# A change to a kernel

A Trainium2 kernel in Tile for eight cores. Each change is traced through the code before it is run; then its result is given, and at the end why.

## The inputs

From the reference program:

~~~python
kernel_name = 'mk_recurrent_d1_jaxref_r2_9564ea'
_drawn_inputs = setup_float32
def setup_float32(seed: int=0):
    np.random.seed(seed)
    _w = jnp.asarray
    def _L0_attn_setup():
        import jax, jax.numpy as jnp
        import numpy as np
        D_MODEL = 1024
        N_HEADS = 16
        HEAD_DIM = D_MODEL // N_HEADS
        SCALE = HEAD_DIM ** (-0.5)
        key = jax.random.key(0)
        ks = jax.random.split(key, 9)
        B, L, D = (4, 2048, D_MODEL)
        s = 1.0 / np.sqrt(D)
        inp = {'x': jax.random.normal(ks[0], (B, L, D), dtype=jnp.float32)}
        inp['Wq'] = jax.random.normal(ks[1], (D, D), dtype=jnp.float32) * s
        inp['bq'] = jnp.zeros((D,), dtype=jnp.float32)
        inp['Wk'] = jax.random.normal(ks[2], (D, D), dtype=jnp.float32) * s
        inp['bk'] = jnp.zeros((D,), dtype=jnp.float32)
        inp['Wv'] = jax.random.normal(ks[3], (D, D), dtype=jnp.float32) * s
        inp['bv'] = jnp.zeros((D,), dtype=jnp.float32)
        inp['Wo'] = jax.random.normal(ks[4], (D, D), dtype=jnp.float32) * s
        inp['bo'] = jnp.zeros((D,), dtype=jnp.float32)
        return inp
    _L0_attn_in = _L0_attn_setup()
    def _L0_ffn_setup():
        import jax, jax.numpy as jnp
        import numpy as np
        E = 8
        K = 2
        CAP = 256
        H = 1024
        F = 4096
        key = jax.random.key(0)
        ks = jax.random.split(key, 6)
        inp = {'hidden_states': jax.random.normal(ks[0], (2, 512, H), jnp.float32), 'router_w': jax.random.normal(ks[1], (E, H), jnp.float32) * (0.01 / np.sqrt(H)), 'w1': jax.random.normal(ks[2], (F, H), jnp.float32) * (1.0 / np.sqrt(H)), 'b1': jax.random.normal(ks[3], (F,), jnp.float32) * 0.01, 'w2': jax.random.normal(ks[4], (H, F), jnp.float32) * (1.0 / np.sqrt(F)), 'b2': jax.random.normal(ks[5], (H,), jnp.float32) * 0.01}
        return inp
    _L0_ffn_in = _L0_ffn_setup()
    _d = {'L0_attn_x': _L0_attn_in['x'], 'L0_attn_Wq': _L0_attn_in['Wq'], 'L0_attn_bq': _L0_attn_in['bq'], 'L0_attn_Wk': _L0_attn_in['Wk'], 'L0_attn_bk': _L0_attn_in['bk'], 'L0_attn_Wv': _L0_attn_in['Wv'], 'L0_attn_bv': _L0_attn_in['bv'], 'L0_attn_Wo': _L0_attn_in['Wo'], 'L0_attn_bo': _L0_attn_in['bo'], 'L0_ffn_router_w': _L0_ffn_in['router_w'], 'L0_ffn_w1': _L0_ffn_in['w1'], 'L0_ffn_b1': _L0_ffn_in['b1'], 'L0_ffn_w2': _L0_ffn_in['w2'], 'L0_ffn_b2': _L0_ffn_in['b2']}
    _x0 = _d['L0_attn_x']
    _d['L0_attn_x'] = jax.random.normal(jax.random.fold_in(jax.random.key(0), 1), (4, 1024, 1024), dtype=_x0.dtype)
    del _x0
    return _d
def setup_float32(seed=0):
    import zlib
    import numpy as np
    out = dict(_drawn_inputs(seed))
    spreads = {'L0_attn_bq': (0.0, 0.432),
     'L0_attn_bk': (0.0, 0.333),
     'L0_attn_bv': (0.0, 0.1),
     'L0_attn_bo': (0.0, 2.0)}
    factors = {'L0_ffn_b1': 8.0, 'L0_ffn_b2': 8.0}
    for name, (base, spread) in spreads.items():
        noise = np.random.default_rng([zlib.crc32(name.encode()), seed]).standard_normal(out[name].shape)
        drawn = base * np.exp(spread * noise) if base else spread * noise
        out[name] = jnp.asarray(drawn.astype(out[name].dtype))
    for name, factor in factors.items():
        out[name] = (out[name] * factor).astype(out[name].dtype)
    return out
def setup_inputs():
    return {k: jnp.asarray(v).astype(jnp.bfloat16) for k, v in setup_float32(0).items()}
~~~

## The kernel

This version passes the check below.

~~~python
import contextlib
import concourse.bass as bass
from concourse import mybir
from concourse.masks import make_identity, make_upper_triangular
ACT = mybir.ActivationFunctionType
ALU = mybir.AluOpType
AX = mybir.AxisListType
BF = mybir.dt.bfloat16
F32 = mybir.dt.float32
U32 = mybir.dt.uint32
I32 = mybir.dt.int32
ALL8 = ("core_a", "core_b", "hbm")
GROUPS = [list(range(8))]
NB = 4
D = 1024
CAP = 256.0
NT = 32
NQ = 4
NG = 2
H = 512
def input_shard_spec():
    return {
        "L0_attn_Wq": (ALL8, None),
        "L0_attn_Wk": (ALL8, None),
        "L0_attn_Wv": (ALL8, None),
        "L0_attn_Wo": ("hbm", None),
        "L0_attn_bq": (ALL8,),
        "L0_attn_bk": (ALL8,),
        "L0_attn_bv": (ALL8,),
        "L0_attn_bo": ("hbm",),
        "L0_ffn_w1": (ALL8, None),
        "L0_ffn_b1": (ALL8,),
        "L0_ffn_w2": (None, ALL8),
        "L0_ffn_b2": ("hbm",),
    }
def kernel(tc, ins, outs):
    nc = tc.nc
    out = outs[0]
    x = ins["L0_attn_x"]
    xrows = x[:, :, :].rearrange("b l d -> (b l) d")
    xhalf = x[:, :, :].rearrange("b l (h d) -> (b l h) d", h=2)
    orows = out[:, :, :].rearrange("b l d -> (b l) d")
    pid_s = nc.sync.partition_id()
    kvd = nc.dram_tensor("kvd", [NB * D, 128], BF)
    TT = nc.vector.tensor_tensor
    TS = nc.vector.tensor_scalar
    STT = nc.vector.scalar_tensor_tensor
    COPY = nc.vector.tensor_copy
    MM = nc.tensor.matmul
    def after(inst, dep):
        tc.add_manual_dep(inst.ins, dep.ins.name, mybir.DependencyInfo(
            mybir.DependencyClass.Sync, mybir.DependencyReason.DATA), reason="pace")
        return inst
    with (
        tc.sbuf_pool(name="const", bufs=1) as cp,
        tc.sbuf_pool(name="big", bufs=1) as bp,
        tc.sbuf_pool(name="work", bufs=2) as wp,
        tc.psum_pool(name="ps", bufs=2) as pp,
        contextlib.ExitStack() as early,
        contextlib.ExitStack() as late,
        tc.manual_schedule(engines={mybir.EngineType.PE, mybir.EngineType.DVE,
                                    mybir.EngineType.Activation, mybir.EngineType.Pool}),
    ):
        ep = early.enter_context(tc.sbuf_pool(name="early", bufs=1))
        pid_v = nc.vector.partition_id()
        rwn = ep.tile([8, D], BF, name="rwn")
        nc.scalar.dma_start(out=rwn[:], in_=ins["L0_ffn_router_w"][:, :])
        wnat = {n: ep.tile([128, D], BF, name="n_" + n) for n in ("Wk", "Wv", "Wq")}
        nc.scalar.dma_start(out=wnat["Wk"][:], in_=ins["L0_attn_Wk"][:, :])
        xs = ep.tile([128, NB, D], BF, name="xs")
        for b in range(NB):
            nc.sync.dma_start(out=xs[:, b, :], in_=x[b, bass.ds(pid_s * 128, 128), :])
        nc.sync.dma_start(out=wnat["Wv"][:], in_=ins["L0_attn_Wv"][:, :])
        bias_b = cp.tile([128, 7], BF, name="bias_b")
        for i, n in enumerate(("bq", "bk", "bv")):
            nc.sync.dma_start(out=bias_b[:, i:i + 1], in_=ins["L0_attn_" + n][:].rearrange("(p o) -> p o", o=1))
        nc.sync.dma_start(
            out=bias_b[:, 3:7], in_=ins["L0_ffn_b1"][:].rearrange("(t p) -> p t", p=128),
            allow_slow_non_contiguous=True)
        w1n = ep.tile([128, 4, D], BF, name="w1n")
        w2n = ep.tile([128, 8, 512], BF, name="w2n")
        won = ep.tile([128, 4, D], BF, name="won")
        bob = cp.tile([128, H], BF, name="bob")
        b2b = cp.tile([128, H], BF, name="b2b")
        ident = cp.tile([128, 128], BF, name="ident")
        make_identity(nc, ident[:])
        ones = cp.tile([128, 128], BF, name="ones")
        nc.vector.memset(ones[:], 1.0)
        triu = ep.tile([128, 128], BF, name="triu")
        make_upper_triangular(nc, triu[:])
        trim = ep.tile([128, 128], BF, name="trim")
        nc.gpsimd.tensor_tensor(out=trim[:], in0=triu[:], in1=ones[:], op=ALU.subtract)
        iota = ep.tile([128, 128], BF, name="iota")
        nc.gpsimd.iota(iota[:], [[1, 128]], base=0, channel_multiplier=0, allow_small_or_imprecise_dtypes=True)
        iota8 = cp.tile([128, 8], F32, name="iota8")
        nc.gpsimd.iota(iota8[:], [[1, 8]], base=0, channel_multiplier=0, allow_small_or_imprecise_dtypes=True)
        iotp = cp.tile([128, 1], F32, name="iotp")
        nc.gpsimd.iota(iotp[:], [[0, 1]], base=0, channel_multiplier=1, allow_small_or_imprecise_dtypes=True)
        iott = ep.tile([128, NT], F32, name="iott")
        nc.gpsimd.iota(iott[:], [[1, NT]], base=0, channel_multiplier=0, allow_small_or_imprecise_dtypes=True)
        iotL = ep.tile([128, 4, 16], BF, name="iotL")
        nc.gpsimd.iota(iotL[:], [[0, 4], [1, 16]], base=1, channel_multiplier=0, allow_small_or_imprecise_dtypes=True)
        iotc = cp.tile([128, 4, 2], F32, name="iotc")
        nc.gpsimd.iota(iotc[:], [[0, 4], [1, 2]], base=0, channel_multiplier=0, allow_small_or_imprecise_dtypes=True)
        mhalf = cp.tile([128, 1], F32, name="mhalf")
        nc.vector.memset(mhalf[:], -0.5)
        onesf = cp.tile([128, H], BF, name="onesf")
        nc.vector.memset(onesf[:], 1.0)
        segm = ep.tile([128, 16, NT], BF, name="segm")
        nc.gpsimd.memset(segm[:], 1.0)
        nc.gpsimd.memset(segm[:, :, 0:1], 0.0)
        def blocks(ap, n=8):
            return [ap[:, k * 128:(k + 1) * 128] for k in range(n)]
        def evac(dst, src, eng):
            if eng == "A":
                return nc.scalar.copy(dst, src)
            if eng == "V":
                return COPY(out=dst, in_=src)
            n = dst.shape[1] // 2
            nc.scalar.copy(dst[:, :n], src[:, :n])
            return COPY(out=dst[:, n:], in_=src[:, n:])
        def transposed(srcs):
            ps = pp.tile([128, 8, 128], BF, name="tps", bufs=2)
            for j, s in enumerate(srcs):
                nc.tensor.transpose(ps[:, j, :], s, ident[:])
            return ps
        def transpose8(dst, srcs, eng):
            return evac(dst, transposed(srcs)[:], eng)
        fillers = []
        def fill(n=1):
            for _ in range(min(n, len(fillers))):
                fillers.pop(0)()
        def ln_part(xt, h, st6=None):
            if st6 is None:
                st6 = wp.tile([128, 2, 6], F32, name="st6")
            nc.vector.bn_stats(out=st6[:, h, :], in_=xt[:, h * 512:(h + 1) * 512])
            return st6
        def ln_stats(xt, stat, rstd, st6=None):
            if st6 is None:
                st6 = ln_part(xt, 0)
            ln_part(xt, 1, st6)
            nc.vector.bn_aggr(out=stat, in_=st6[:])
            TS(out=rstd, in0=stat[:, 1:2], scalar1=1e-5, scalar2=None, op0=ALU.add)
        def ln_rstd(rstd):
            nc.gpsimd.tensor_tensor(out=rstd, in0=rstd, in1=mhalf[:], op=ALU.pow)
        def ln_apply(xt, stat, rstd):
            xn = wp.tile([128, D], BF, name="xn")
            TS(out=xn[:], in0=xt, scalar1=stat[:, 0:1], scalar2=rstd, op0=ALU.subtract, op1=ALU.mult)
            return xn
        def exchange(dst, src, stream, **kw):
            with tc.collective(replica_groups=GROUPS, shared_outs=[dst], shared_ins=[],
                               sems=1, stream=stream) as cc:
                (recv,) = cc.sems
                inc = cc.remote_dma_broadcast_einops(dst, src, remote_sem=recv, **kw)
                return cc.wait_inc(recv, inc, acquire=[dst], acquire_for_writing=[])
        wT = {}
        def make_wT(n, eng):
            wT[n] = cp.tile([128, 8, 128], BF, name="T_" + n)
            return transpose8(wT[n][:], blocks(wnat[n]), eng)
        stat = ep.tile([128, NB, 2], F32, name="stat")
        rstd = ep.tile([128, NB], F32, name="rstd")
        lps = pp.tile([128, NB + 1, 8], F32, name="sm", bufs=1)
        rT = {}
        xnb = {}
        xT = {}
        def raw_T(b, eng):
            rT[b] = ep.tile([128, 8, 128], BF, name="rT", bufs=2)
            transpose8(rT[b][:], blocks(xs[:, b, :]), eng)
        def logits(b):
            for k in range(8):
                MM(lps[:, b, :], lhsT=rT[b][:, k, :], rhs=rwT[:, k, :], start=(k == 0), stop=(k == 7))
        def normalize(b):
            xnb[b] = ln_apply(xs[:, b, :], stat[:, b, :], rstd[:, b:b + 1])
        def xn_T(xn, eng):
            xo = wp.tile([128, 8, 128], BF, name="xo", bufs=3)
            return xo, transpose8(xo[:], blocks(xn), eng)
        def send_x(b, xo):
            xT[b] = bp.tile([128, 8, 8, 128], BF, name=f"xT{b}", tag="xT", bufs=4)
            exchange(xT[b][:], xo[:], "x", repeat="R p k t -> S p R k t")
        def own_stats(b, st6=None):
            ln_stats(xs[:, b, :], stat[:, b, :], rstd[:, b:b + 1], st6)
        own_stats(0)
        ln_rstd(rstd[:, 0:1])
        part = ln_part(xs[:, 1, :], 0)
        rwT = ep.tile([128, 8, 8], BF, name="rwT")
        rps = pp.tile([128, 8, 8], BF, name="tps", bufs=2)
        for k in range(8):
            nc.tensor.transpose(rps[:, k, :], rwn[:, k * 128:(k + 1) * 128], ident[:8, :8])
        nc.scalar.copy(rwT[:], rps[:])
        raw_T(0, "A")
        for k in range(8):
            MM(lps[:, NB, :], lhsT=ones[:], rhs=rwT[:, k, :], start=(k == 0), stop=(k == 7))
        raw_T(1, "A")
        normalize(0)
        own_stats(1, part)
        xo, _ = xn_T(xnb[0], "AV")
        send_x(0, xo)
        logits(0)
        ln_rstd(rstd[:, 1:2])
        own_stats(2)
        raw_T(2, "A")
        logits(1)
        ln_rstd(rstd[:, 2:3])
        own_stats(3)
        raw_T(3, "A")
        logits(2)
        ln_rstd(rstd[:, 3:4])
        normalize(1)
        logits(3)
        lraw = ep.tile([128, NB + 1, 8], F32, name="lraw")
        COPY(out=lraw[:], in_=lps[:])
        lg = ep.tile([128, NB, 8], F32, name="lg")
        top = ep.tile([128, NB, 8], F32, name="top")
        idx = ep.tile([128, NB, 8], U32, name="idx")
        pay = ep.tile([128, NB, 4], F32, name="pay")
        ex4 = ep.tile([128, NB, 8], F32, name="ex4")
        se = ep.tile([128, NB], F32, name="se")
        TT(out=lg[:], in0=lraw[:, NB:NB + 1, :].to_broadcast([128, NB, 8]),
           in1=stat[:, :, 0:1].to_broadcast([128, NB, 8]), op=ALU.mult)
        TT(out=lg[:], in0=lraw[:, 0:NB, :], in1=lg[:], op=ALU.subtract)
        TT(out=lg[:], in0=lg[:], in1=rstd[:].unsqueeze(2).to_broadcast([128, NB, 8]), op=ALU.mult)
        xo, _ = xn_T(xnb[1], "A")
        for b in range(NB):
            nc.vector.max(out=top[:, b, :], in_=lg[:, b, :])
        TT(out=ex4[:], in0=top[:], in1=top[:, :, 0:1].to_broadcast([128, NB, 8]), op=ALU.subtract)
        nc.scalar.activation(ex4[:], ex4[:], ACT.Exp)
        make_wT("Wk", "A")
        make_wT("Wv", "A")
        for b in range(NB):
            nc.vector.max_index(out=idx[:, b, :], in_max=top[:, b, :], in_values=lg[:, b, :])
        COPY(out=pay[:, :, 0:2], in_=idx[:, :, 0:2])
        nc.vector.tensor_reduce(out=se[:], in_=ex4[:], axis=AX.X, op=ALU.add)
        nc.vector.reciprocal(out=se[:], in_=se[:])
        TT(out=pay[:, :, 2:4], in0=ex4[:, :, 0:2], in1=se[:].unsqueeze(2).to_broadcast([128, NB, 2]), op=ALU.mult)
        pall = ep.tile([128, 8, NB, 4], F32, name="pall")
        exchange(pall[:], pay[:], "r", repeat="R p b v -> S p R b v")
        send_x(1, xo)
        bias = cp.tile([128, 7], F32, name="bias")
        COPY(out=bias[:], in_=bias_b[:])
        carry = cp.tile([128, NB], F32, name="carry")
        phk = {}
        kvs = {}
        def proj(w, xt, half):
            ps = pp.tile([128, 512], F32, name="mm", bufs=3)
            for k in range(8):
                MM(ps[:], lhsT=wT[w][:, k, :], rhs=xt[:, half * 4:half * 4 + 4, k, :],
                   start=(k == 0), stop=(k == 7))
            return ps
        def phi(ps, col, tag="ph"):
            ex = wp.tile([128, 512], BF, name="phe")
            nc.scalar.activation(ex[:], ps[:], ACT.Exp, bias=bias[:, col:col + 1])
            re = wp.tile([128, 512], BF, name="phr")
            act = nc.scalar.activation(re[:], ps[:], ACT.Relu, bias=bias[:, col:col + 1])
            ph = wp.tile([128, 512], BF, name=tag)
            STT(out=ph[:], in0=ex[:], scalar=1.0, in1=re[:], op0=ALU.min, op1=ALU.add)
            return ph, act
        psk = {}
        def k_proj(b, half):
            psk[b, half] = proj("Wk", xT[b], half)
        def k_phi(b, half):
            phk[b, half], act = phi(psk[b, half], 1)
            return act
        def k_half(b, half):
            k_proj(b, half)
            return k_phi(b, half)
        def v_half(b, half):
            v_proj(b, half)
            v_sum(b, half)
        psv = {}
        def v_proj(b, half):
            psv[b, half] = proj("Wv", xT[b], half)
        def v_sum(b, half, between=None):
            kv = ep.tile([128, H], F32, name="kv", bufs=2)
            STT(out=kv[:], in0=psv[b, half][:], scalar=bias[:, 2:3], in1=phk[b, half][:], op0=ALU.add, op1=ALU.mult,
                accum_out=carry[:, b:b + 1] if half == 0 else None)
            kvs[b, half] = ep.tile([128, H], BF, name="kvs", bufs=2)
            if between:
                between()
            nc.vector.tensor_tensor_scan(
                out=kvs[b, half][:], data0=onesf[:], data1=kv[:],
                initial=(0.0 if half == 0 else carry[:, b:b + 1]), op0=ALU.mult, op1=ALU.add)
        def kv_store(b, half):
            ps = pp.tile([128, 4, 128], BF, name="kps", bufs=1)
            for j in range(4):
                nc.tensor.transpose(ps[:, j, :], kvs[b, half][:, j * 128:(j + 1) * 128], ident[:])
            kvt = ep.tile([128, 4, 128], BF, name="kvt", bufs=2)
            nc.scalar.copy(kvt[:], ps[:])
            r0 = b * D + half * H
            nc.sync.dma_start(out=kvd[r0:r0 + H, :].rearrange("(j p) c -> p j c", p=128), in_=kvt[:])
        pe = ep.tile([128, 4, NT], F32, name="pe")
        COPY(out=pe[:].rearrange("p v (b r) -> p v b r", r=8), in_=pall[:].rearrange("p r b v -> p v b r"))
        oh = ep.tile([128, 16, NT], BF, name="oh")
        for j in range(2):
            TT(out=oh[:, j * 8:(j + 1) * 8, :], in0=iota8[:].unsqueeze(2).to_broadcast([128, 8, NT]),
               in1=pe[:, j, :].unsqueeze(1).to_broadcast([128, 8, NT]), op=ALU.is_equal)
        run = ep.tile([128, 16, NT], BF, name="run")
        nc.vector.tensor_tensor_scan(
            out=run[:].rearrange("p a t -> p (a t)"), data0=segm[:].rearrange("p a t -> p (a t)"),
            data1=oh[:].rearrange("p a t -> p (a t)"), initial=0.0, op0=ALU.mult, op1=ALU.add)
        ev1 = k_half(0, 0)
        for ft in range(4):
            after(nc.sync.dma_start(out=w1n[:, ft, :], in_=ins["L0_ffn_w1"][ft * 128:(ft + 1) * 128, :]), ev1)
        after(nc.sync.dma_start(out=wnat["Wq"][:], in_=ins["L0_attn_Wq"][:, :]), ev1)
        pos = pp.tile([128, 16, NT], F32, name="sm", bufs=1)
        MM(pos[:], lhsT=trim[:], rhs=oh[:], start=True, stop=False)
        MM(pos[:], lhsT=ones[:], rhs=run[:], start=False, stop=False)
        MM(pos[:, 8:16, :], lhsT=ones[:], rhs=run[:, 0:8, NT - 1:NT].to_broadcast([128, 8, NT]),
           start=False, stop=True)
        kp = ep.tile([128, 16, NT], BF, name="kp")
        STT(out=kp[:], in0=pos[:], scalar=CAP, in1=oh[:], op0=ALU.is_le, op1=ALU.mult)
        kj = ep.tile([128, 2, NT], F32, name="kj")
        nc.vector.tensor_reduce(
            out=kj[:], in_=kp[:].rearrange("p (j e) t -> p j t e", j=2), axis=AX.X, op=ALU.add)
        kept = ep.tile([128, NT], BF, name="kept")
        TT(out=kept[:], in0=kj[:, 0, :], in1=kj[:, 1, :], op=ALU.max)
        krun = ep.tile([128, NT], BF, name="krun")
        nc.vector.tensor_tensor_scan(
            out=krun[:], data0=onesf[:, :NT], data1=kept[:], initial=0.0, op0=ALU.mult, op1=ALU.add)
        v_proj(0, 0)
        pk = pp.tile([128, 2, NT], F32, name="sm", bufs=1)
        MM(pk[:, 0, :], lhsT=trim[:], rhs=kept[:], start=True, stop=False)
        MM(pk[:, 0, :], lhsT=ones[:], rhs=krun[:], start=False, stop=True)
        MM(pk[:, 1, :], lhsT=ones[:], rhs=kept[:], start=True, stop=True)
        si = ep.tile([128, 3, NT], I32, name="si")
        STT(out=si[:, 0, :], in0=pk[:, 0, :], scalar=127.0, in1=kept[:], op0=ALU.add, op1=ALU.mult)
        TS(out=si[:, 1, :], in0=si[:, 0, :], scalar1=127, scalar2=None, op0=ALU.bitwise_and)
        TS(out=si[:, 2, :], in0=si[:, 0, :], scalar1=7, scalar2=None, op0=ALU.arith_shift_right)
        def mine(ap):
            return ap.rearrange("p (b r) -> p b r", r=8)[:, :, bass.ds(pid_v, 1)]
        hif = ep.tile([128, NB, 1], F32, name="hif")
        COPY(out=hif[:], in_=mine(si[:, 1, :]))
        lof = ep.tile([128, NB, 1], F32, name="lof")
        COPY(out=lof[:], in_=mine(si[:, 2, :]))
        til = ep.tile([128, NB, 1], F32, name="til")
        TS(out=til[:], in0=mine(iott[:]), scalar1=1.0, scalar2=None, op0=ALU.add)
        pj = ep.tile([128, 2, NT], F32, name="pj")
        TT(out=pj[:], in0=kj[:], in1=pe[:, 2:4, :], op=ALU.mult)
        ptok = ep.tile([128, NB, 1], F32, name="ptok")
        TT(out=ptok[:], in0=mine(pj[:, 0, :]), in1=mine(pj[:, 1, :]), op=ALU.add)
        rhsB = ep.tile([128, NB, 3, 16], BF, name="rhsB")
        ohl = ep.tile([128, NB, 16], BF, name="ohl")
        TT(out=ohl[:], in0=iotL[:], in1=lof[:].to_broadcast([128, NB, 16]), op=ALU.is_equal)
        TS(out=rhsB[:, :, 0, :], in0=ohl[:], scalar1=iotp[:, 0:1], scalar2=None, op0=ALU.mult)
        TT(out=rhsB[:, :, 1, :], in0=ohl[:], in1=til[:].to_broadcast([128, NB, 16]), op=ALU.mult)
        TT(out=rhsB[:, :, 2, :], in0=ohl[:], in1=ptok[:].to_broadcast([128, NB, 16]), op=ALU.mult)
        ohh = ep.tile([128, NB, 128], BF, name="ohh")
        for b in range(NB):
            TS(out=ohh[:, b, :], in0=iota[:], scalar1=hif[:, b, 0:1], scalar2=None, op0=ALU.is_equal)
        fl = ep.tile([128, 2, NT], F32, name="fl")
        STT(out=fl[:, 0, :], in0=pk[:, 1, :], scalar=0.0, in1=iott[:], op0=ALU.is_gt, op1=ALU.mult)
        TS(out=fl[:, 1, :], in0=pk[:, 1, :], scalar1=128.0, scalar2=64.0, op0=ALU.is_ge, op1=ALU.mult)
        k_proj(0, 1)
        pl = pp.tile([128, 48], F32, name="sm", bufs=1)
        for b in range(NB):
            MM(pl[:], lhsT=ohh[:, b, :], rhs=rhsB[:, b, :, :], start=(b == 0), stop=(b == NB - 1))
        slo = ep.tile([128, 48], BF, name="slo")
        ev = COPY(out=slo[:], in_=pl[:])
        for i in range(4):
            after(nc.sync.dma_start(out=w2n[:, 2 * i:2 * i + 2, :], in_=ins["L0_ffn_w2"][i * 256:(i + 1) * 256, :].rearrange(
                "(t p) f -> p t f", p=128)), ev)
        sla = ep.tile([128, 8, 48], BF, name="sla")
        exchange(sla[:], slo[:], "r", repeat="R p v -> S p R v")
        w1T = cp.tile([128, 4, 8, 128], BF, name="w1T")
        w2T = cp.tile([128, 4, D], BF, name="w2T")
        woT = cp.tile([128, 8, H], BF, name="woT")
        def fill_w1(ft):
            fillers.append(lambda: transpose8(w1T[:, ft, :, :], blocks(w1n[:, ft, :]), "AV"[ft % 2]))
        def fill_wo(et):
            fillers.append(lambda: transpose8(woT[:, :, et * 128:(et + 1) * 128], blocks(won[:, et, :]), "V"))
        def fill_w2(hh):
            def go():
                ps = transposed([w2n[:, 2 * hh + j, ft * 128:(ft + 1) * 128] for ft in range(4) for j in range(2)])
                COPY(out=w2T[:, :, hh * 256:(hh + 1) * 256], in_=ps[:].rearrange("p (f j) h -> p f (j h)", j=2))
            fillers.append(go)
        for ft in range(4):
            fill_w1(ft)
        fillers.append(lambda: make_wT("Wq", "A"))
        for hh in range(4):
            fill_w2(hh)
        for et in range(4):
            fill_wo(et)
        normalize(2)
        xo2, _ = xn_T(xnb[2], "A")
        v_sum(0, 0)
        k_phi(0, 1)
        v_proj(0, 1)
        kv_store(0, 0)
        k_proj(1, 0)
        sl = ep.tile([128, 3, 16], F32, name="sl")
        nc.vector.tensor_reduce(out=sl[:].rearrange("p v s -> p (v s)"),
                                in_=sla[:].rearrange("p r v -> p v r"), axis=AX.X, op=ALU.add)
        tokf = ep.tile([128, 16], F32, name="tokf")
        STT(out=tokf[:], in0=sl[:, 1, :], scalar=128.0, in1=sl[:, 0, :], op0=ALU.mult, op1=ALU.add)
        tokc = ep.tile([128, 16], F32, name="tokc")
        TS(out=tokc[:], in0=tokf[:], scalar1=-128.0, scalar2=0.0, op0=ALU.add, op1=ALU.max)
        own = ep.tile([128, NG, 1], U32, name="own")
        COPY(out=own[:], in_=tokc[:].rearrange("p (g r) -> p g r", g=NG)[:, :, bass.ds(pid_v, 1)])
        xg = [ep.tile([128, D], BF, name=f"xg{g}") for g in range(NG)]
        gat = []
        for g in range(NG):
            gat.append(nc.gpsimd.indirect_dma_start(
                out=xg[g][:], out_offset=None, in_=xrows,
                in_offset=bass.IndirectOffsetOnAxis(ap=own[:, g, :], axis=0)))
        ix2 = ep.tile([128, 16, 2], F32, name="ix2")
        STT(out=ix2[:], in0=tokc[:].unsqueeze(2).to_broadcast([128, 16, 2]), scalar=2.0,
            in1=iotc[:, 0:1, :].to_broadcast([128, 16, 2]), op0=ALU.mult, op1=ALU.add)
        own2 = cp.tile([128, NQ, 1], U32, name="own2")
        COPY(out=own2[:], in_=ix2[:].rearrange("p (q j) c -> p q (j c)", q=NQ)[:, :, bass.ds(pid_v, 1)])
        hp2 = ep.tile([128, 16, 2], F32, name="hp2")
        TS(out=hp2[:], in0=sl[:, 2, :].unsqueeze(2).to_broadcast([128, 16, 2]),
           scalar1=0.5, scalar2=None, op0=ALU.mult)
        hp = cp.tile([128, NQ, 1], F32, name="hp")
        COPY(out=hp[:], in_=hp2[:].rearrange("p (q j) c -> p q (j c)", q=NQ)[:, :, bass.ds(pid_v, 1)])
        tok = cp.tile([128, 16], U32, name="tok")
        COPY(out=tok[:], in_=tokc[:])
        toks = cp.tile([128, 16], U32, name="toks")
        tk2 = ep.tile([128, 16], F32, name="tk2")
        TS(out=tk2[:], in0=sl[:, 1, :], scalar1=0.5, scalar2=32768.0, op0=ALU.is_lt, op1=ALU.mult)
        STT(out=toks[:], in0=tokf[:], scalar=-128.0, in1=tk2[:], op0=ALU.add, op1=ALU.add)
        TT(out=fl[:, 1, :], in0=fl[:, 1, :], in1=iott[:], op=ALU.add)
        flm = ep.tile([128, 2], F32, name="flm")
        nc.vector.tensor_reduce(out=flm[:, 0:1], in_=fl[:, 0, :], axis=AX.X, op=ALU.max)
        nc.vector.tensor_reduce(out=flm[:, 1:2], in_=fl[:, 1, :], axis=AX.X, op=ALU.min)
        fli = cp.tile([128, 2], I32, name="fli")
        ev = COPY(out=fli[:], in_=flm[:])
        after(nc.sync.dma_start(out=won[:], in_=ins["L0_attn_Wo"][:, :].rearrange("(t p) d -> p t d", p=128)), ev)
        after(nc.sync.dma_start(out=bob[:], in_=ins["L0_attn_bo"][:].partition_broadcast(128)), ev)
        after(nc.sync.dma_start(out=b2b[:], in_=ins["L0_ffn_b2"][:].partition_broadcast(128)), ev)
        v_sum(0, 1)
        k_phi(1, 0)
        fill()
        v_proj(1, 0)
        kv_store(0, 1)
        gstat = cp.tile([128, NG, 2], F32, name="gstat")
        grstd = cp.tile([128, NG], F32, name="grstd")
        gT = {}
        xng = {}
        def g_stats(g):
            ln_stats(xg[g][:], gstat[:, g, :], grstd[:, g:g + 1])
            ln_rstd(grstd[:, g:g + 1])
        def g_apply(g):
            xng[g] = ln_apply(xg[g][:], gstat[:, g, :], grstd[:, g:g + 1])
        def send_g(g, xo):
            gT[g] = bp.tile([128, 8, 8, 128], BF, name=f"gT{g}", tag="xT", bufs=4)
            exchange(gT[g][:], xo[:], "x", repeat="R p k t -> S p R k t")
        fill()
        k_proj(1, 1)
        g_stats(0)
        v_sum(1, 0, lambda: g_apply(0))
        xo, ev = xn_T(xng[0], "AV")
        send_g(0, xo)
        send_x(2, xo2)
        k_phi(1, 1)
        v_proj(1, 1)
        kv_store(1, 0)
        fill(2)
        g_stats(1)
        v_sum(1, 1, lambda: g_apply(1))
        normalize(3)
        xo3, ev = xn_T(xnb[3], "A")
        send_x(3, xo3)
        xog1, _ = xn_T(xng[1], "V")
        send_g(1, xog1)
        fill()
        kv_store(1, 1)
        fill(4)
        first = nc.sync.value_load(fli[0:1, 1:2], min_val=0, max_val=127)
        copies = iter(range(NT - 1, -1, -1))
        def copy_tile(dep):
            t = next(copies, None)
            if t is not None:
                after(nc.sync.dma_start(
                    out=orows[t * 128:(t + 1) * 128, :], in_=xrows[t * 128:(t + 1) * 128, :], cond=(first <= t)), dep)
        kvg, pq, ctr, hT, s2 = {}, {}, {}, {}, {}
        def gather_kv(g):
            kvg[g] = lp.tile([128, 8, 128], BF, name="kvg", bufs=2)
            for r in range(8):
                nc.gpsimd.indirect_dma_start(
                    out=kvg[g][:, r, :], out_offset=None, in_=kvd[:, :],
                    in_offset=bass.IndirectOffsetOnAxis(ap=tok[:, g * 8 + r:g * 8 + r + 1], axis=0))
        def gather_x(q):
            nc.gpsimd.indirect_dma_start(
                out=xf[q][:], out_offset=None, in_=xhalf,
                in_offset=bass.IndirectOffsetOnAxis(ap=own2[:, q, :], axis=0))
        def q_proj(g):
            pq[g] = [phi(proj("Wq", gT[g], half), 0, "pq")[0] for half in range(2)]
        def context(g):
            kps = pp.tile([128, 8, 128], BF, name="tps", bufs=2)
            for r in range(8):
                nc.tensor.transpose(kps[:, r, :], kvg[g][:, r, :], ident[:])
            ctx = lp.tile([128, 4, 2, 2, 128], BF, name="ctx")
            for half in range(2):
                STT(out=ctx[:, :, 0, half, :], in0=kps[:, half * 4:half * 4 + 4, :], scalar=0.125,
                    in1=pq[g][half][:].rearrange("p (r t) -> p r t", t=128), op0=ALU.mult, op1=ALU.mult)
            COPY(out=ctx[:, :, 1, :, :], in_=ctx[:, :, 0, :, :])
            ctr[g] = lp.tile([128, 8, 2, 128], BF, name="ctr", bufs=2)
            exchange(ctr[g][:], ctx[:].rearrange("p j c h t -> p (j c) h t"), "c",
                     rearrange="R p S h t -> S p R h t")
        def ffn1(q, then={}):
            if q:
                hT[q] = lp.tile([128, 4, H], BF, name="hT", bufs=1) if q % 2 else hT[0]
            for ft in range(4):
                ps = pp.tile([128, 512], F32, name="mm", bufs=3)
                for k in range(8):
                    MM(ps[:], lhsT=w1T[:, ft, k, :], rhs=gT[q // 2][:, (q % 2) * 4:(q % 2) * 4 + 4, k, :],
                       start=(k == 0), stop=(k == 7))
                act = nc.scalar.activation(hT[q][:, ft, :], ps[:], ACT.Gelu, bias=bias[:, 3 + ft:4 + ft])
                copy_tile(act)
                fill()
                then.get(ft, lambda: None)()
        def ffn2(q, then={}):
            yt = lp.tile([128, 8, H], BF, name="yt", bufs=2)
            for i in range(8):
                j, c = divmod(i, 2)
                ps = pp.tile([128, 512], F32, name="mm", bufs=3)
                for ft in range(4):
                    MM(ps[:], lhsT=hT[q][:, ft, j * 128:(j + 1) * 128], rhs=w2T[:, ft, c * H:c * H + H],
                       start=(ft == 0), stop=(ft == 3))
                ev = nc.scalar.copy(yt[:, i, :], ps[:])
                copy_tile(ev)
                then.get(i, lambda: None)()
            yr[q] = lp.tile([128, 8, H], BF, name="yr", bufs=2)
            exchange(yr[q][:], yt[:], "y", rearrange="R p S e -> S p R e")
        def out_proj(q):
            sps = pp.tile([128, H], F32, name="sps", bufs=1)
            for r in range(8):
                MM(sps[:], lhsT=ctr[q // 2][:, r, q % 2, :], rhs=woT[:, r, :], start=(r == 0), stop=(r == 7))
            s2[q] = lp.tile([128, H], F32, name="s2", bufs=2)
            TT(out=s2[q][:], in0=sps[:], in1=bob[:], op=ALU.add)
            TS(out=s2[q][:], in0=s2[q][:], scalar1=hp[:, q, 0:1], scalar2=None, op0=ALU.mult)
        def finish_sum(q):
            y = yr[q]
            fin[q] = lp.tile([128, H], F32, name="f")
            if q == NQ - 1:
                ps = pp.tile([128, 512], F32, name="mm", bufs=3)
                for r in range(8):
                    MM(ps[:], lhsT=ident[:], rhs=y[:, r, :], start=(r == 0), stop=(r == 7))
                TT(out=fin[q][:], in0=ps[:], in1=b2b[:], op=ALU.add)
                return
            TT(out=y[:, 0:4, :], in0=y[:, 0:4, :], in1=y[:, 4:8, :], op=ALU.add)
            TT(out=y[:, 0:2, :], in0=y[:, 0:2, :], in1=y[:, 2:4, :], op=ALU.add)
            TT(out=fin[q][:], in0=y[:, 0, :], in1=y[:, 1, :], op=ALU.add)
            TT(out=fin[q][:], in0=fin[q][:], in1=b2b[:], op=ALU.add)
        def finish(q):
            f = fin[q]
            th = lp.tile([128, H], F32, name="th")
            nc.scalar.activation(th[:], f[:], ACT.Tanh, scale=hp[:, q, 0:1])
            TT(out=f[:], in0=f[:], in1=s2[q][:], op=ALU.mult)
            STT(out=f[:], in0=th[:], scalar=1.0, in1=f[:], op0=ALU.add, op1=ALU.mult)
            res = lp.tile([128, H], BF, name="res", bufs=1)
            TT(out=res[:], in0=f[:], in1=xf[q][:], op=ALU.add)
            og[q] = lp.tile([128, 8, H], BF, name="og", bufs=2)
            exchange(og[q][:], res[:], "o", repeat="R p e -> S p R e")
        def scatter(q):
            for j in range(4):
                sc = nc.gpsimd.indirect_dma_start(
                    out=orows, out_offset=bass.IndirectOffsetOnAxis(
                        ap=toks[:, q * 4 + j:q * 4 + j + 1], axis=0),
                    in_=og[q][:, 2 * j:2 * j + 2, :].rearrange("p c e -> p (c e)"), in_offset=None,
                    bounds_check=NB * D - 1, oob_is_err=False)
                tc.declare_no_dep(sc.ins, group="scatter", reason="distinct rows")
                tc.add_to_no_dep_group("scatter", sc.ins)
        hT[0] = cp.tile([128, 4, H], BF, name="hT0")
        q_proj(0)
        ffn1(0)
        k_half(2, 0)
        v_half(2, 0)
        fill(99)
        kv_store(2, 0)
        last = nc.values_load(fli[0:1, 0:1], min_val=0, max_val=NT - 1,
                              skip_runtime_bounds_check_because="a tile index from a max over 0..31")
        def kv_half(b, half):
            k_half(b, half)
            v_half(b, half)
            kv_store(b, half)
        with tc.If(last >= 20):
            kv_half(2, 1)
            with tc.If(last >= 24):
                kv_half(3, 0)
                with tc.If(last >= 28):
                    kv_half(3, 1)
        early.close()
        lp = late.enter_context(tc.sbuf_pool(name="late", bufs=1, reuse_waits="tile"))
        xf = [lp.tile([128, H], BF, name=f"xf{q}") for q in range(NQ)]
        yr, fin, og = {}, {}, {}
        gather_kv(0)
        for q in range(NQ):
            gather_x(q)
        ffn2(0)
        context(0)
        q_proj(1)
        gather_kv(1)
        ffn1(1, {1: lambda: out_proj(0), 2: lambda: finish_sum(0)})
        context(1)
        ffn2(1, {2: lambda: finish(0)})
        out_proj(1)
        ffn1(2, {2: lambda: finish_sum(1)})
        out_proj(2)
        ffn2(2, {2: lambda: finish(1)})
        scatter(0)
        scatter(1)
        out_proj(3)
        ffn1(3, {2: lambda: finish_sum(2)})
        ffn2(3, {2: lambda: finish(2)})
        scatter(2)
        finish_sum(3)
        finish(3)
        scatter(3)
~~~

## The check

Each version is built for the chip and then run in the instruction-level simulator with its race detector on. The run must end, and the outputs must be finite and agree with the reference within bounds. A version can fail by a data race, a semaphore race, a deadlock, NaN or inf, wrong values, a read of memory that it has not written, or a refusal by the build. The simulator fills memory that was never written with NaN and refuses most reads of bytes that still belong to an earlier tile. Tile gives a tile its slot at its first write; tiles of one tag take their slots in the order in which the code first writes them, while other ready work may be reordered; a deadlock over slots is found when the kernel is built.

## Change 1, to the kernel above

~~~diff
--- before.py
+++ after.py
@@ -172,7 +172,7 @@
         def normalize(b):
             xnb[b] = ln_apply(xs[:, b, :], stat[:, b, :], rstd[:, b:b + 1])
         def xn_T(xn, eng):
-            xo = wp.tile([128, 8, 128], BF, name="xo", bufs=3)
+            xo = wp.tile([128, 8, 128], BF, name="xo", bufs=4)
             return xo, transpose8(xo[:], blocks(xn), eng)
         def send_x(b, xo):
             xT[b] = bp.tile([128, 8, 8, 128], BF, name=f"xT{b}", tag="xT", bufs=4)
@@ -234,6 +234,15 @@
         TT(out=pay[:, :, 2:4], in0=ex4[:, :, 0:2], in1=se[:].unsqueeze(2).to_broadcast([128, NB, 2]), op=ALU.mult)
         pall = ep.tile([128, 8, NB, 4], F32, name="pall")
         exchange(pall[:], pay[:], "r", repeat="R p b v -> S p R b v")
+        def mine(ap):
+            return ap.rearrange("p (b r) -> p b r", r=8)[:, :, bass.ds(pid_v, 1)]
+        vals = ep.tile([128, NB, 7], BF, name="vals")
+        COPY(out=vals[:, :, 0:1], in_=iotp[:].unsqueeze(1).to_broadcast([128, NB, 1]))
+        TS(out=vals[:, :, 1:2], in0=mine(iott[:]), scalar1=1.0, scalar2=None, op0=ALU.add)
+        COPY(out=vals[:, :, 3:4], in_=stat[:, :, 0:1])
+        COPY(out=vals[:, :, 5:6], in_=rstd[:].unsqueeze(2))
+        TT(out=vals[:, :, 4:5], in0=stat[:, :, 0:1], in1=vals[:, :, 3:4], op=ALU.subtract)
+        TT(out=vals[:, :, 6:7], in0=rstd[:].unsqueeze(2), in1=vals[:, :, 5:6], op=ALU.subtract)
         send_x(1, xo)
         bias = cp.tile([128, 7], F32, name="bias")
         COPY(out=bias[:], in_=bias_b[:])
@@ -325,24 +334,18 @@
         STT(out=si[:, 0, :], in0=pk[:, 0, :], scalar=127.0, in1=kept[:], op0=ALU.add, op1=ALU.mult)
         TS(out=si[:, 1, :], in0=si[:, 0, :], scalar1=127, scalar2=None, op0=ALU.bitwise_and)
         TS(out=si[:, 2, :], in0=si[:, 0, :], scalar1=7, scalar2=None, op0=ALU.arith_shift_right)
-        def mine(ap):
-            return ap.rearrange("p (b r) -> p b r", r=8)[:, :, bass.ds(pid_v, 1)]
         hif = ep.tile([128, NB, 1], F32, name="hif")
         COPY(out=hif[:], in_=mine(si[:, 1, :]))
         lof = ep.tile([128, NB, 1], F32, name="lof")
         COPY(out=lof[:], in_=mine(si[:, 2, :]))
-        til = ep.tile([128, NB, 1], F32, name="til")
-        TS(out=til[:], in0=mine(iott[:]), scalar1=1.0, scalar2=None, op0=ALU.add)
         pj = ep.tile([128, 2, NT], F32, name="pj")
         TT(out=pj[:], in0=kj[:], in1=pe[:, 2:4, :], op=ALU.mult)
-        ptok = ep.tile([128, NB, 1], F32, name="ptok")
-        TT(out=ptok[:], in0=mine(pj[:, 0, :]), in1=mine(pj[:, 1, :]), op=ALU.add)
-        rhsB = ep.tile([128, NB, 3, 16], BF, name="rhsB")
+        TT(out=vals[:, :, 2:3], in0=mine(pj[:, 0, :]), in1=mine(pj[:, 1, :]), op=ALU.add)
         ohl = ep.tile([128, NB, 16], BF, name="ohl")
         TT(out=ohl[:], in0=iotL[:], in1=lof[:].to_broadcast([128, NB, 16]), op=ALU.is_equal)
-        TS(out=rhsB[:, :, 0, :], in0=ohl[:], scalar1=iotp[:, 0:1], scalar2=None, op0=ALU.mult)
-        TT(out=rhsB[:, :, 1, :], in0=ohl[:], in1=til[:].to_broadcast([128, NB, 16]), op=ALU.mult)
-        TT(out=rhsB[:, :, 2, :], in0=ohl[:], in1=ptok[:].to_broadcast([128, NB, 16]), op=ALU.mult)
+        rhsB = ep.tile([128, NB, 7, 16], BF, name="rhsB")
+        TT(out=rhsB[:], in0=ohl[:].unsqueeze(2).to_broadcast([128, NB, 7, 16]),
+           in1=vals[:].unsqueeze(3).to_broadcast([128, NB, 7, 16]), op=ALU.mult)
         ohh = ep.tile([128, NB, 128], BF, name="ohh")
         for b in range(NB):
             TS(out=ohh[:, b, :], in0=iota[:], scalar1=hif[:, b, 0:1], scalar2=None, op0=ALU.is_equal)
@@ -350,15 +353,15 @@
         STT(out=fl[:, 0, :], in0=pk[:, 1, :], scalar=0.0, in1=iott[:], op0=ALU.is_gt, op1=ALU.mult)
         TS(out=fl[:, 1, :], in0=pk[:, 1, :], scalar1=128.0, scalar2=64.0, op0=ALU.is_ge, op1=ALU.mult)
         k_proj(0, 1)
-        pl = pp.tile([128, 48], F32, name="sm", bufs=1)
+        pl = pp.tile([128, 112], F32, name="sm", bufs=1)
         for b in range(NB):
-            MM(pl[:], lhsT=ohh[:, b, :], rhs=rhsB[:, b, :, :], start=(b == 0), stop=(b == NB - 1))
-        slo = ep.tile([128, 48], BF, name="slo")
+            MM(pl[:], lhsT=ohh[:, b, :], rhs=rhsB[:, b, :, :].rearrange("p v s -> p (v s)"), start=(b == 0), stop=(b == NB - 1))
+        slo = ep.tile([128, 112], BF, name="slo")
         ev = COPY(out=slo[:], in_=pl[:])
         for i in range(4):
             after(nc.sync.dma_start(out=w2n[:, 2 * i:2 * i + 2, :], in_=ins["L0_ffn_w2"][i * 256:(i + 1) * 256, :].rearrange(
                 "(t p) f -> p t f", p=128)), ev)
-        sla = ep.tile([128, 8, 48], BF, name="sla")
+        sla = ep.tile([128, 8, 112], BF, name="sla")
         exchange(sla[:], slo[:], "r", repeat="R p v -> S p R v")
         w1T = cp.tile([128, 4, 8, 128], BF, name="w1T")
         w2T = cp.tile([128, 4, D], BF, name="w2T")
@@ -386,9 +389,11 @@
         v_proj(0, 1)
         kv_store(0, 0)
         k_proj(1, 0)
-        sl = ep.tile([128, 3, 16], F32, name="sl")
-        nc.vector.tensor_reduce(out=sl[:].rearrange("p v s -> p (v s)"),
-                                in_=sla[:].rearrange("p r v -> p v r"), axis=AX.X, op=ALU.add)
+        sl = ep.tile([128, 7, 16], F32, name="sl")
+        def merge(a, b):
+            nc.vector.tensor_reduce(out=sl[:, a:b, :].rearrange("p v s -> p (v s)"),
+                                    in_=sla[:, :, a * 16:b * 16].rearrange("p r v -> p v r"), axis=AX.X, op=ALU.add)
+        merge(0, 3)
         tokf = ep.tile([128, 16], F32, name="tokf")
         STT(out=tokf[:], in0=sl[:, 1, :], scalar=128.0, in1=sl[:, 0, :], op0=ALU.mult, op1=ALU.add)
         tokc = ep.tile([128, 16], F32, name="tokc")
@@ -401,6 +406,13 @@
             gat.append(nc.gpsimd.indirect_dma_start(
                 out=xg[g][:], out_offset=None, in_=xrows,
                 in_offset=bass.IndirectOffsetOnAxis(ap=own[:, g, :], axis=0)))
+        merge(3, 7)
+        gst2 = ep.tile([128, 2, 16], F32, name="gst2")
+        slv = sl[:, 3:7, :].rearrange("p (k h) s -> p k h s", h=2)
+        TT(out=gst2[:], in0=slv[:, :, 0, :], in1=slv[:, :, 1, :], op=ALU.add)
+        gst = ep.tile([128, 2, NG, 1], F32, name="gst")
+        for k in range(2):
+            COPY(out=gst[:, k, :, :], in_=gst2[:, k, :].rearrange("p (g r) -> p g r", g=NG)[:, :, bass.ds(pid_v, 1)])
         ix2 = ep.tile([128, 16, 2], F32, name="ix2")
         STT(out=ix2[:], in0=tokc[:].unsqueeze(2).to_broadcast([128, 16, 2]), scalar=2.0,
             in1=iotc[:, 0:1, :].to_broadcast([128, 16, 2]), op0=ALU.mult, op1=ALU.add)
@@ -423,47 +435,42 @@
         nc.vector.tensor_reduce(out=flm[:, 1:2], in_=fl[:, 1, :], axis=AX.X, op=ALU.min)
         fli = cp.tile([128, 2], I32, name="fli")
         ev = COPY(out=fli[:], in_=flm[:])
-        after(nc.sync.dma_start(out=won[:], in_=ins["L0_attn_Wo"][:, :].rearrange("(t p) d -> p t d", p=128)), ev)
-        after(nc.sync.dma_start(out=bob[:], in_=ins["L0_attn_bo"][:].partition_broadcast(128)), ev)
-        after(nc.sync.dma_start(out=b2b[:], in_=ins["L0_ffn_b2"][:].partition_broadcast(128)), ev)
         v_sum(0, 1)
         k_phi(1, 0)
         fill()
         v_proj(1, 0)
         kv_store(0, 1)
-        gstat = cp.tile([128, NG, 2], F32, name="gstat")
-        grstd = cp.tile([128, NG], F32, name="grstd")
         gT = {}
         xng = {}
-        def g_stats(g):
-            ln_stats(xg[g][:], gstat[:, g, :], grstd[:, g:g + 1])
-            ln_rstd(grstd[:, g:g + 1])
         def g_apply(g):
-            xng[g] = ln_apply(xg[g][:], gstat[:, g, :], grstd[:, g:g + 1])
+            xng[g] = ln_apply(xg[g][:], gst[:, 0, g, :], gst[:, 1, g, :])
         def send_g(g, xo):
             gT[g] = bp.tile([128, 8, 8, 128], BF, name=f"gT{g}", tag="xT", bufs=4)
             exchange(gT[g][:], xo[:], "x", repeat="R p k t -> S p R k t")
         fill()
         k_proj(1, 1)
-        g_stats(0)
-        v_sum(1, 0, lambda: g_apply(0))
+        g_apply(0)
         xo, ev = xn_T(xng[0], "AV")
         send_g(0, xo)
-        send_x(2, xo2)
+        after(nc.sync.dma_start(out=won[:], in_=ins["L0_attn_Wo"][:, :].rearrange("(t p) d -> p t d", p=128)), ev)
+        after(nc.sync.dma_start(out=bob[:], in_=ins["L0_attn_bo"][:].partition_broadcast(128)), ev)
+        after(nc.sync.dma_start(out=b2b[:], in_=ins["L0_ffn_b2"][:].partition_broadcast(128)), ev)
+        v_sum(1, 0)
         k_phi(1, 1)
         v_proj(1, 1)
         kv_store(1, 0)
+        fill()
+        g_apply(1)
+        xog1, _ = xn_T(xng[1], "V")
+        normalize(3)
+        xo3, _ = xn_T(xnb[3], "A")
+        v_sum(1, 1)
+        send_x(2, xo2)
+        send_x(3, xo3)
+        send_g(1, xog1)
+        fill(4)
+        kv_store(1, 1)
         fill(2)
-        g_stats(1)
-        v_sum(1, 1, lambda: g_apply(1))
-        normalize(3)
-        xo3, ev = xn_T(xnb[3], "A")
-        send_x(3, xo3)
-        xog1, _ = xn_T(xng[1], "V")
-        send_g(1, xog1)
-        fill()
-        kv_store(1, 1)
-        fill(4)
         first = nc.sync.value_load(fli[0:1, 1:2], min_val=0, max_val=127)
         copies = iter(range(NT - 1, -1, -1))
         def copy_tile(dep):
@@ -525,7 +532,7 @@
             sps = pp.tile([128, H], F32, name="sps", bufs=1)
             for r in range(8):
                 MM(sps[:], lhsT=ctr[q // 2][:, r, q % 2, :], rhs=woT[:, r, :], start=(r == 0), stop=(r == 7))
-            s2[q] = lp.tile([128, H], F32, name="s2", bufs=2)
+            s2[q] = lp.tile([128, H], F32, name="s2", bufs=3)
             TT(out=s2[q][:], in0=sps[:], in1=bob[:], op=ALU.add)
             TS(out=s2[q][:], in0=s2[q][:], scalar1=hp[:, q, 0:1], scalar2=None, op0=ALU.mult)
         def finish_sum(q):
@@ -587,21 +594,23 @@
         for q in range(NQ):
             gather_x(q)
         ffn2(0)
+        gather_kv(1)
+        ffn1(1)
         context(0)
         q_proj(1)
-        gather_kv(1)
-        ffn1(1, {1: lambda: out_proj(0), 2: lambda: finish_sum(0)})
+        ffn2(1, {2: lambda: finish_sum(0)})
         context(1)
-        ffn2(1, {2: lambda: finish(0)})
+        out_proj(0)
+        ffn1(2, {0: lambda: finish(0), 2: lambda: finish_sum(1)})
         out_proj(1)
-        ffn1(2, {2: lambda: finish_sum(1)})
         out_proj(2)
-        ffn2(2, {2: lambda: finish(1)})
+        finish(1)
+        ffn2(2)
         scatter(0)
+        out_proj(3)
+        ffn1(3, {2: lambda: finish_sum(2), 3: lambda: finish(2)})
         scatter(1)
-        out_proj(3)
-        ffn1(3, {2: lambda: finish_sum(2)})
-        ffn2(3, {2: lambda: finish(2)})
+        ffn2(3)
         scatter(2)
         finish_sum(3)
         finish(3)
~~~

### Trace

1. Hunks in order.
 - `xo` goes from 3 to 4 buffers.
 - `mine` moves up, and `vals` [128,4,7] BF is filled with partition, tile+1, mean hi/lo and rstd hi/lo.
 - `til` and `ptok` go. `rhsB` becomes [128,4,7,16], written by one product.
 - `pl`, `slo` and `sla` widen from 48 to 112 columns.
 - `sl` becomes [128,7,16], merged in two parts, then `gst2` and `gst`.
 - `gstat`, `grstd` and `g_stats` go. The `won`, `bob` and `b2b` loads move, and `send_x(2)` and the fills are reordered.
 - `s2` goes to 3 buffers. The late sequence is reordered.

2. Who writes the sources of `vals`? `iotp` and `iott` come from Pool iotas, and `pid_v` is set at the top. `stat` and `rstd` for all four b are complete before `lg` reads them, hence before `vals`. Column 4 reads column 3 and column 6 reads column 5, each written just above, and tile tracking supplies the waits. Column 2 is written after `pj`, before `rhsB`. All seven columns have a writer.

3. Operand shapes of the product: `ohl` becomes [128,4,1,16] and `vals` [128,4,7,1], both broadcast to [128,4,7,16]. That is three free dimensions per operand; the Trainium skill gives tensor_tensor three 3-D patterns, partitions being counted apart from the element steps. It fits without merging. Each operand is SBUF, starting at partition 0.

4. Values. Partition ≤127 and tile+1 ≤32 are exact in bf16. The probability was rounded to bf16 in the old product too. Does bf16 spoil mean and rstd? hi = bf16(v) and lo = bf16(v − hi) leave about 2^-17 relative error. Each slot has one token in the one-hot product, so PSUM holds the bf16 value, `slo` stores it exactly, and seven of eight cores contribute zero to `merge`. `gst2` adds hi and lo in F32, so the error is far below that of the bf16 `xn`.

5. Indices. Column v of `pl` occupies 16v..16v+15. `merge(0,3)` reads 0..47 and `merge(3,7)` reads 48..111. `slv` splits columns 3..6 as k=0 (3,4: mean) and k=1 (5,6: rstd). `gst` takes slot g*8+pid, as `own` does, on the same partition. The gathered row is (tile)*128+p, and `xs` on core r holds rows r*128.. of batch b, which is tile b*8+r. So the statistics belong to the gathered token. `gst[:, 0, g, :]` is [128,1], and `stat[:, 0:1]` in `ln_apply` is legal on it.

6. Empty slots: mean and rstd are 0, so `xn` is 0 where it used to be row 0 normalised. `toks` for them is −128 + 32768 = 32640, above 4095, so the scatter drops them. Nothing divides by that rstd, so the values stay finite.

7. PSUM: `pl` is 448 bytes in one bank. Tag "sm" has one buffer; `fl`'s two reads of `pk` precede `pl`'s first matmul in the code. The group has start at b=0, stop at b=3, and no neighbour in the bank.

8. `xo` slots. The order is xo0(0), xo1(1), xo2(2), g0(3), g1(0), xo3(1). When g1 is written, xo0 has long been sent; when xo3 is written, xo1 has been sent. `xo2` stays unsent through both and keeps slot 2. `xn` has two slots and each is transposed before its second successor.

9. Tag "xT": first writes are xT0, xT1, gT0, xT2, xT3, gT1. xT3 takes xT0's slot, last read by `v_proj(0, 1)`, earlier. gT1 takes xT1's, last read by `v_proj(1, 1)`, also earlier. Nothing waits on a later reader.

10. "mm" with three buffers: at `k_proj(1, 1)`, psv(1,0) and psk(1,1) are live. `v_sum(1, 0)` and `k_phi(1, 1)` precede `v_proj(1, 1)`. The inserted `g_apply(0)` needs only the gather and `gst`, neither depending on `v_sum(1, 0)`. No cycle.

11. Moved loads: `ev` is now the COPY from "AV" evac, issued before. Fill counts are 1+1+1+4+2 = 9 of 13, so w1, Wq and w2 are done before `q_proj(0)`. The four `wo` fillers run in `ffn1(0)`, after the `won` load. `bob` and `b2b` are read only late.

12. The removed `g_stats` had a Pool pow; its wait leaves with it. `mhalf` still serves `ln_rstd`.

13. Late slots.
 - `s2`: 0, 1, 2 allocated in turn. `finish(0)` precedes `out_proj(1)`, and s2[3] reuses s2[0]'s slot.
 - "f", one buffer: sum0, finish0, sum1, finish1, sum2, finish2, sum3, finish3.
 - `yr`: yr[2] needs `finish_sum(0)` (in `ffn2(1)`), and yr[3] needs `finish_sum(1)` (in `ffn1(2)`); both earlier.
 - `og`: og[2] at ft 3 of `ffn1(3)` needs `scatter(0)`, issued before. og[3] needs `scatter(1)`, also before.
 - "pq": `context(0)` reads both halves before `q_proj(1)`. `kvg` has two slots.
 - `hT[0]`: `ffn2(0)` precedes `ffn1(2)`. `hT` odd: `ffn2(1)` precedes `ffn1(3)`.
 
14. Is a scatter overtaken by a tile copy? Copies number 4+8+4+8+4 = 28 by the end of `ffn1(2)`, and the last four fall in `ffn2(2)`. `scatter(0)` follows in program order, and both name `orows`, so the tracker orders them. Only scatters are exempted, among themselves.

15. Space in bytes per partition, 32-byte padding.
 - const: 448 small + 512 + 3072 + 6144 + 24576 + 4096 = 38848.
 - big: 65536.
 - work: 128 + 4096 + 8192 + 8192 = 20608.
 - late: xf 4096, kvg 4096, ctx 4096, ctr 8192, hT 4096, yt 16384, yr 16384, s2 6144, f and th 4096, res 1024, og 16384 = 84992.
 
 The total is 209984 against about 212,800 usable, leaving about 2,800. The early phase is near 190 KiB. It fits, though hidden builder allocations are not printed.

16. Weighing: no race, slot cycle, missing writer or index slip was found. The narrowest place is the late space total, closed by the margin of about 2,800 bytes. The riskiest new access is the late rewrite of `xo` while `xo2` waits, closed by `name="xo", bufs=4`. The carried statistics are closed by the hi/lo columns and `gst2`. A pass is expected.

Verdict before the run: it passes the check (chance of passing: 86 in 100).

### Result

The version passed the check.

## Why change 1 passed

A near version deadlocked:

~~~text
concourse.bass_interp.DeadlockException: Deadlock detected!
Tile pq_1240 (needed by I-1241, InstTensorScalarPtr from kernel.py::264) is waiting for a slot of tag 'pq' (without tag= or offset=, a tile's tag is its name) of pool 'work' (bufs=2); all of that tag's slots are held by pq_839, pq_854.
If the tiles on a line above must be live at the same time, raise bufs= for their tag or give some of them another tag.
Core 0, ins I-1256, InstTensorScalarPtr from kernel.py::264 deadlocked waiting for instruction I-1241, InstTensorScalarPtr from kernel.py::264 to start in instruction I-1256
[cut]
~~~

From that version to this one:

~~~diff
--- before.py
+++ after.py
@@ -596,7 +596,7 @@
         ffn2(0)
         gather_kv(1)
-        q_proj(1)
         ffn1(1)
         context(0)
+        q_proj(1)
         ffn2(1, {2: lambda: finish_sum(0)})
         context(1)
~~~

The reordered late sequence could most easily have broken on tag `pq`. `phi` allocates it as `ph = wp.tile([128, 512], BF, name=tag)` in pool `work`, which has `bufs=2`. One `q_proj(g)` makes two such tiles, one per half, so `q_proj(0)` fills both slots. Their only reader is the `STT` in `context(0)`, through `in1=pq[g][half][:]`. This version writes `context(0)` and then `q_proj(1)`, so both slots have been read before the third tile is first written.

The near version differs only in placing `q_proj(1)` before `ffn1(1)` and `context(0)`. Its message says `pq_1240`, needed by I-1241, waits for a slot of tag `pq` (bufs=2), held by `pq_839` and `pq_854`. These are most likely the two halves of `q_proj(0)`. I-1241 is likely the `STT` that ends `phi` for half 0 of `q_proj(1)`, and I-1256 the same instruction for half 1. `tc.manual_schedule` names the DVE engine, so the code's order stands there: the releasing reads of `context(0)` sit behind the waiting write and are never reached.

The slot count and order come from the code; the held slots come from the message. The kernel before change 1 also wrote `context(0)` ahead of `q_proj(1)`, and change 1 kept that order while moving both.

The trace in hindsight. The forecast was right. Step 13 decided it: "`context(0)` reads both halves before `q_proj(1)`" is the relation whose reversal deadlocked. It was given one line there, while step 16 named `xo` as the riskiest access. A three-buffer `xo` in this version's order is not run.

The recount gives 448 bytes for `pl`, 9 of 13 fillers, 28 tile copies, 32640 for empty slots, and 209984 bytes against about 212,800, leaving about 2,800.

The result settles step 15's doubt about hidden allocations for this build, and the slot orders of steps 8 to 10 and 13 in the checker. Step 14 rests on the tracker ordering copies and scatters over `orows`; the pass agrees with that but does not settle the chip.

To carry over. When a change reorders stage calls under a manual schedule, count for each tag how many tiles one call takes; if one call fills all `bufs`, check that the stage reading those tiles is written before the next call that allocates them.
